# A change to a kernel

A Trainium2 kernel in raw Bass. Each change is traced through the code before it is run; then its result is given, and at the end why.

## The inputs

The reference program's inputs, by name, type and shape:

~~~text
x: float32 [4, 256, 128]
ctx_1024: float32 [4, 256, 128]
mask_1x1xSxS2_ik0: int32 [1, 1, 256, 256]
mask_BxS2_bk0: bool [4, 256]
L0_xattn_w_q: float32 [128, 128]
L0_xattn_b_q: float32 [128]
L0_xattn_w_k: float32 [128, 128]
L0_xattn_b_k: float32 [128]
L0_xattn_w_v: float32 [128, 128]
L0_xattn_b_v: float32 [128]
L0_xattn_w_o: float32 [128, 128]
L0_xattn_b_o: float32 [128]
L0_ffn_classifier_weight: float32 [40, 128]
L0_ffn_e_score_correction_bias: float32 [40]
L0_ffn_gate_up_proj: float32 [40, 128, 128]
L0_ffn_down_proj: float32 [32, 128, 64]
L1_xattn_Wq: float32 [128, 128]
L1_xattn_bq: float32 [128]
L1_xattn_Wk: float32 [128, 128]
L1_xattn_bk: float32 [128]
L1_xattn_Wo: float32 [128, 128]
L1_xattn_bo: float32 [128]
L1_ffn_scale: float32 [128]
L1_ffn_centroids: float32 [8, 128]
L1_ffn_up_w: float32 [8, 128, 512]
L1_ffn_down_w: float32 [8, 256, 128]
~~~

## The kernel

This version passes the check below. Parts that the changes do not touch are left out, as marked.

~~~python
import math
from contextlib import ExitStack
import numpy as np
import concourse.bass as bass
from concourse import mybir
F32 = mybir.dt.float32
F32R = mybir.dt.float32r
BF16 = mybir.dt.bfloat16
I32 = mybir.dt.int32
U8 = mybir.dt.uint8
ALU = mybir.AluOpType
ACT = mybir.ActivationFunctionType
AX = mybir.AxisListType
P = 128
B, S, D = 4, 256, 128
T = B * S
TILES = T // P
QT = S // P
H0, DK = 16, 8
PAIRS = H0 // 2
# ... lines 21 to 25 left out
UNITS = 16
CHUNK = UNITS * P
GROUPS, GT = 2, 512
# ... lines 29 to 37 left out
DOWN_LAG = 3
N_DENSE = GROUPS * UNITS
LOW_ON_DVE = N_DENSE - 1
HID = CHUNK // E1
BLOCKS = GT // P + E1 - 1
ROW = 264
# ... lines 44 to 48 left out
for _name, _n in (("bq", 1), ("bqr", 1), ("bk", 1), ("bkr", 1), ("wq", D), ("wqr", D), ("wk", D), ("wkr", D),
                  ("wv", D), ("wo", D), ("wq1", D), ("wk1", D), ("wo1", D), ("cls", E_ALL), ("cent", E1),
                  ("bq1", 1), ("bk1", 1), ("scale", 1)):
# ... lines 52 to 57 left out
def misc_uses():
    uses = []
    for s in range(SLOTS):
        uses += [t for t in slot_tasks(s) if t[0] in MISC_READER]
    for n in range(2 * N_DENSE):
# ... lines 63 to 87 stand in the diff
        return [("kproj", 0), ("xT", 0), ("qproj", 0), ("kproj", 1), ("xT", 1), ("qproj", 1), ("vproj", 0)]
    if s == PAIRS - 1:
        tasks.append(("vproj", 1))
    for b in range(B):
        for name, at in PREP.items():
            if b > 1 and s == PAIRS * (b - 2) + at:
# ... lines 94 to 98 left out
def tail_tasks(s, b):
    return [(name, b) for name, at in TAIL.items() if s == PAIRS * b + B_START + PAIRS + 1 + at]
def unit_tasks(n, late):
# ... lines 102 to 110 stand in the diff
    uses = misc_uses()
    k = uses.index(task)
    return sum(1 for t in uses[:k + 1] if MISC_READER[t[0]] == MISC_READER[task[0]])
def build(nc, x, ctx_t, ctx_tok, mask_q, mask_k, pad, small, rows, experts, ident, rope, sel, sort, fill, out):
    with ExitStack() as ctx:
        def sb(name, shape, dt=F32):
            return ctx.enter_context(nc.sbuf_tensor(name, shape, dt))
        def sem(name):
            return ctx.enter_context(nc.semaphore(name))
        psum = ctx.enter_context(nc.psum_tensor("psum", [P, 8, 512], F32))
        row_blocks = [nc.dram_tensor(f"row_blocks{g}", [BLOCKS * P, ROW], F32, kind="Internal").ap() for g in range(GROUPS)]
# ... lines 122 to 136 left out
        ropet = sb("ropet", [P, 4, S])
# ... lines 138 to 143 left out
        late = sb("late", [P, 4096])
# ... lines 145 to 148 left out
        xnT = sb("xnT", [P, 2, S])
        early = sb("early", [P, 6144])
# ... lines 151 to 180 left out
        cls32 = xnT
        wT = sb("wT", [P, T], BF16)
        ws0 = sb("ws0", [P, 3, 2, CHUNK], F32R)
        we = big[:, :].rearrange("p (h n) -> p h n", h=2)
        xs = sb("xs", [P, 2, T], F32R)
# ... lines 186 to 195 stand in the diff
        pT1 = [[halves[1][:, a, :].rearrange("p (k q) -> p k q", k=QT) for a in range(2)],
               [ctxn[:, :, :, :].rearrange("p a t d -> p (a t d)").rearrange("p (k q) -> p k q", k=QT), ctxnT[:, :, :]]]
        nm1 = sb("nm1", [P, 2, QT])
        sum1 = sb("sum1", [P, 2, QT])
        row_tok = late[:, 0:4 * ROW].rearrange("p (t c) -> p t c", c=ROW)
        sortc = sb("sortc", [P, SORT_COLS])
        row_blk = [t.rearrange("p (j c) -> p j c", c=ROW) for t in (
            early[:, 2560:2560 + BLOCKS * ROW],
            late[:, 4 * ROW:4 * ROW + BLOCKS * ROW])]
# ... lines 205 to 207 left out
        place_i = sb("place_i", [P, GROUPS, 4], I32)
        token_i = sb("token_i", [P, GROUPS, BLOCKS], I32)
        weight_i = sb("weight_i", [P, GROUPS, BLOCKS], I32)
# ... lines 211 to 223 left out
        so_le = so[:, 160:160 + BLOCKS * E1].rearrange("p (j e) -> p j e", e=E1)
        so_n, so_first, so_end = so[:, 248:256], so[:, 256:264], so[:, 264:272]
        so_expert = so[:, 276:276 + BLOCKS]
        in_x, in_x1, in_xrest, in_ctx0, in_ctx, in_qkw, in_small, in_ident, in_rope, in_ropek, in_mask, in_rows, in_pad, in_late = (
            sem(n) for n in ("in_x", "in_x1", "in_xrest", "in_ctx0", "in_ctx", "in_qkw", "in_small", "in_ident", "in_rope", "in_ropek",
                             "in_mask", "in_rows", "in_pad", "in_late"))
        ones_rows = sem("ones_rows")
        in_raw = [sem(f"in_raw{i}") for i in range(12)]
        scratch_k = [sem(f"scratch_k{b}") for b in range(B)]
        scratch_q = [sem(f"scratch_q{b}") for b in range(B)]
        stack_in = [sem(f"stack_in{b}") for b in range(B)]
        maxrow_in = [sem(f"maxrow_in{b}") for b in range(B)]
        out_done = sem("out_done")
        in_sort, filled, rows_out, out_rows = (sem(n) for n in ("in_sort", "filled", "rows_out", "out_rows"))
        blocks_in = [[sem(f"blocks_in{g}{c}") for c in range(2)] for g in range(GROUPS)]
        place_ready, weight_ready, token_ready = (sem(n) for n in ("place_ready", "weight_ready", "token_ready"))
        blk_u, blk_h, blk_y, blk_xhi, blk_silu, blk_hid, blk_hhi, blk_hlo, blk_out = (
            sem(n) for n in ("blk_u", "blk_h", "blk_y", "blk_xhi", "blk_silu", "blk_hid", "blk_hhi", "blk_hlo", "blk_out"))
        dve_self, pool_self, act_self = sem("dve_self"), sem("pool_self"), sem("act_self")
        misc_full, misc_dve, misc_act = sem("misc_full"), sem("misc_dve"), sem("misc_act")
        consts_ready, masks_ready, norm_stats, normed = (sem(n) for n in ("consts_ready", "masks_ready", "norm_stats", "normed"))
        maxes_read = sem("maxes_read")
        hidden_ready, up_read, nm1_ready, dve_consts, qk_ready, routed, x4_ready = (
            sem(n) for n in ("hidden_ready", "up_read", "nm1_ready", "dve_consts", "qk_ready",
                             "routed", "x4_ready"))
        last_lo_ready, csum_done = sem("last_lo_ready"), sem("csum_done")
        rw_ready, skip_normed, rms_ready, shift_ready = (
            sem(n) for n in ("rw_ready", "skip_normed", "rms_ready", "shift_ready"))
        rstd_ready, qks_ready, pool_consts, wsplit, lo_ready, acc4_ready = (
            sem(n) for n in ("rstd_ready", "qks_ready", "pool_consts", "wsplit", "lo_ready", "acc4_ready"))
        exps_done, pv_evicted, act_exp_rt, silu_ready, hi_ready, y_evicted, whi_ready, xsq_done, qhi_ready = (
            sem(n) for n in ("exps_done", "pv_evicted", "act_exp_rt", "silu_ready", "hi_ready", "y_evicted",
                             "whi_ready", "xsq_done", "qhi_ready"))
        notfull_done, scores_max, scores_exp, pv_done, gates_done, wb_done, y_done = (
            sem(n) for n in ("notfull_done", "scores_max", "scores_exp", "pv_done", "gates_done", "wb_done", "y_done"))
# ... lines 259 to 264 left out
        def small_w(name):
            return sm[:, SM[name][0]:SM[name][1]]
# ... lines 267 to 291 left out
        def _(sp):
# ... lines 293 to 296 left out
            sp.dma_start(id32[:, :], ident).then_inc(in_ident, 16)
            sp.dma_start(sm[:, 0:SMALL_QK], small[:, 0:SMALL_QK]).then_inc(in_qkw, 16)
            sp.dma_start(ctxT[:, 0:S], ctx_t[:, 0:S]).then_inc(in_ctx0, 16)
            sp.dma_start(ropet[:, 2:4, :], rope[:, 2:4, :]).then_inc(in_ropek, 16)
            sp.dma_start(maskq_i[:, 0, :, :], mask_q).then_inc(in_mask, 16)
            sp.dma_start(maskq_i[:, 1, :, :], mask_k).then_inc(in_mask, 16)
            sp.dma_start(ropet[:, 0:2, :], rope[:, 0:2, :]).then_inc(in_rope, 16)
            x_batches(1, 2, in_x1)
            sp.dma_start(ctxT[:, S:T], ctx_t[:, S:T]).then_inc(in_ctx, 16)
            sp.dma_start(sm[:, SMALL_QK:SMALL], small[:, SMALL_QK:SMALL]).then_inc(in_small, 16)
            sp.dma_start(rowb[:, :], rows.to_broadcast([P, ROWS])).then_inc(in_rows, 16)
            def late_loads():
                x_batches(2, B, in_xrest)
                sp.dma_start(sg[:, :, :], sel[:, 0:1024]).then_inc(in_late, 16)
                sp.dma_start(h32[:, :, :], sel[:, 1024:2048]).then_inc(in_late, 16)
                sp.dma_start(pad8, pad.to_broadcast([P, T])).then_inc(in_pad, 16)
                sp.dma_start(ctxk[:, :, :], ctx_tok.rearrange("(t p) d -> p t d", p=P)).then_inc(in_late, 16)
            def stack_batch(b):
# ... lines 315 to 320 left out
                def read_both(t, r, first):
                    src = qk_scratch[b, r, t].rearrange("l (d j) q -> (l d) (j q)", j=PAIRS)
                    sp.dma_start(rows_of(t, r, first), src).then_inc(stack_in[b], 16)
                def read_turned(r):
                    src = qk_scratch[b, r, 0].rearrange("l (d j) q -> l d (j q)", j=PAIRS)
                    for half in range(2):
                        sp.dma_start(rows_of(0, r, 16)[8 * half:8 * (half + 1), :], src[1 - half]).then_inc(stack_in[b], 16)
                sp.wait_ge(qks_ready, 2 * b + 1)
                write(1, scratch_k[b])
                sp.wait_ge(scratch_k[b], 32)
                if b >= 3:
                    sp.wait_ge(scores_exp, PAIRS * (b - 2))
                read_both(1, 0, 0)
                sp.wait_ge(qks_ready, 2 * b + 2)
# ... lines 335 to 338 left out
                sp.wait_ge(scratch_q[b], 32)
# ... lines 340 to 342 left out
            def maxrow_batch(b):
                sp.wait_ge(misc_dve, misc_reads(("maxT", b)))
                for r in range(2):
                    sp.dma_start(stacks[64 * r + 32:64 * r + 33, 0, b % 3, :, :].bitcast(F32),
# ... lines 347 to 352 left out
                            late_loads()
                    if name == "maxT":
                        maxrow_batch(b)
# ... lines 356 to 362 stand in the diff
                sp.dma_start(row_blk[g][:, 0:4, :], blocks_of[:, 0:4, :]).then_inc(blocks_in[g][0], 16)
                sp.dma_start(row_blk[g][:, 4:BLOCKS, :], blocks_of[:, 4:BLOCKS, :]).then_inc(blocks_in[g][1], 16)
        @block.gpsimd
        def _(pool):
# ... lines 367 to 380 left out
            def inv_sqrt(n, at):
                pool.wait_ge(norm_stats, n + 1)
                then(nc.gpsimd.tensor_scalar_add(veps[:, at, :], mv[:, at, :, 1], LN_EPS))
                nc.gpsimd.tensor_tensor(rstd[:, at, :], veps[:, at, :], half[:, 0, :], ALU.pow).then_inc(rstd_ready, 1)
# ... lines 385 to 436 left out
            def late_task(name, b):
                if name == "oproj":
                    inv_sqrt(ln_index(1, b), ln_index(1, b) % 2)
                if name in ("part0", "part1", "part2"):
                    split_routing(b, int(name[-1]))
                if name == "yT":
                    inv_sqrt_group(ln_index(2, b))
                if name == "oproj1":
                    rms_factor(b)
                if name == "skip":
                    inv_sqrt_group(ln_index(3, b))
                    skip_shift(b)
                if name == "rank":
                    pool.wait_ge(skip_normed, 2 * (b + 1))
                    if b == 0:
                        pool.wait_ge(wsplit, 24)
                    else:
# ... lines 454 to 467 stand in the diff
                        late_task(name, b)
                if n < LOW_ON_DVE:
                    pool.wait_ge(hi_ready, n + 1)
                    nc.gpsimd.tensor_tensor(hs(n)[:, 1, :], h32[:, n % 2, :], hs(n)[:, 0, :].bitcast(F32),
                                            ALU.subtract).then_inc(lo_ready, 1)
# ... lines 473 to 488 stand in the diff
            def unpack_selectors():
                act.wait_ge(in_late, 48)
                nc.scalar.copy(seln[:, 0:8, :], sg[:, :, :].rearrange("p a (b n) -> p (a b) n", n=P))
# ... lines 492 to 509 left out
            def evict(task, dst, src, bias=None):
                act.wait_ge(misc_full, misc_index(task) + 1)
                if bias is None:
                    nc.scalar.copy(dst, src).then_inc(misc_act, 1)
                else:
                    nc.scalar.activation(dst, src, ACT.Identity, bias=bias).then_inc(misc_act, 1)
            def misc_task(name, b):
                task = (name, b)
                m = misc_bank(task) if name in MISC_READER else None
                if name == "xT":
                    evict(task, xnT[:, b % 2, :], m[:, 0:S])
# ... lines 521 to 526 left out
                elif name == "ctxT":
                    evict(task, ctxnT[:, b % 2, :], m[:, 0:S])
                elif name == "logits":
                    act.wait_ge(misc_dve, misc_reads(task))
                    for t in range(QT):
                        last = nc.scalar.activation(rt_e[:, t, :], rt_s[:, t, :], ACT.Exp,
# ... lines 533 to 539 stand in the diff
                    evict(task, q1T[b][:, :, :].rearrange("p b q -> p (b q)"), m, small_w("bq1"))
                elif name in ("s1", "s1_"):
                    k = int(name == "s1_")
                    act.wait_ge(nm1_ready, 2 * b + k + 1)
                    for t in range(QT):
# ... lines 545 to 552 stand in the diff
                    act.wait_ge(shift_ready, b + 1)
                    a = int(name != "dist")
                    for t in range(QT):
# ... lines 556 to 558 left out
                elif name == "xT4":
                    act.wait_ge(misc_dve, misc_reads(task))
                    nc.scalar.activation(xsq[:, :, :], cls32[:, :, :], ACT.Square).then_inc(xsq_done, 1)
                elif name in ("xb0", "xb1", "xb2"):
                    c = int(name[-1])
                    n_cols = P * (min(4 * c + 4, BLOCKS) - 4 * c)
                    act.wait_ge(misc_full, misc_index(task) + 1)
                    if b == 1:
                        act.wait_ge(blk_u, BLOCKS)
                    nc.scalar.activation(xbT[c][:, 0, 0:n_cols], m[:, 0:n_cols], ACT.Identity,
                                         scale=small_w("scale")).then_inc(blk_xhi, 1)
# ... lines 570 to 602 left out
            for n in range(N_DENSE):
                act.wait_ge(gates_done, n + 1)
# ... lines 605 to 612 left out
                if n == UNITS + DOWN_LAG - 1:
                    act.wait_ge(y_done, UNITS)
                    nc.scalar.copy(yT[:, :], psum[:, 5, :]).then_inc(y_evicted, 1)
                for late in range(2):
                    for name, b in unit_tasks(n, late):
                        misc_task(name, b)
            hidden_high(N_DENSE - 1)
            act.wait_ge(y_done, N_DENSE)
            act.wait_ge(misc_full, misc_index(("yT", 0)) + 1)
            nc.scalar.copy(yT[:, :], psum[:, 5, :]).then_inc(y_evicted, 1)
# ... lines 623 to 629 stand in the diff
                        act.wait_ge(blk_u, n + 1)
                        if n >= 2:
                            act.wait_ge(blk_hid, n - 1)
                        nc.scalar.activation(sg[:, n % 2, 0:HID], psum[:, n % 2, 0:HID], ACT.Silu).then_inc(blk_silu, 1)
                    if 1 <= i <= BLOCKS:
                        n = BLOCKS * g + i - 1
# ... lines 636 to 642 stand in the diff
            own = [0]
            def then(ins):
                own[0] += 1
                ins.then_inc(dve_self, 1)
                dve.wait_ge(dve_self, own[0])
            def norm_begin(at, src):
                for t in range(QT):
                    last = nc.vector.bn_stats(stats[:, at, t, :], src[:, t, :])
                then(last)
                for t in range(QT):
                    last = nc.vector.bn_aggr(mv[:, at, t, :], stats[:, at, t, :])
# ... lines 654 to 702 left out
            def misc_task(name, b):
# ... lines 704 to 709 left out
                if name in ("qproj", "kproj"):
# ... lines 711 to 713 left out
                    nc.vector.scalar_tensor_tensor(rot[:, b % 2, t, 1, :], m[:, S:2 * S], small_w(names[1]),
                                                   ropet[:, 2 * t + 1, :], ALU.add,
                                                   ALU.mult).then_inc(misc_dve, 1)
                    dve.wait_ge(misc_dve, misc_reads(task))
# ... lines 718 to 725 left out
                elif name == "vproj":
# ... lines 727 to 732 left out
                    last.then_inc(misc_dve, 1)
# ... lines 734 to 736 left out
                elif name == "maxT":
                    nc.vector.tensor_copy(maxrow[:, b % 2, :], m[0:16, 0:S]).then_inc(misc_dve, 1)
                    dve.wait_ge(misc_dve, misc_reads(task))
                elif name in ("ctx0", "ctx1"):
# ... lines 741 to 743 left out
                    nc.vector.tensor_tensor(ctxn[:, b % 2, t, :].rearrange("p (h d) -> p h d", d=DK), v[:, :, 0:DK],
                                            rden[:, t, :].unsqueeze(2).to_broadcast([P, H0, DK]),
                                            ALU.mult).then_inc(misc_dve, 1)
                elif name == "oproj":
                    then(nc.vector.tensor_tensor(x_in[:, 2 * b:2 * b + 2, :], x_in[:, 2 * b:2 * b + 2, :],
                                                 rowb[:, ROW_BO:ROW_BO + D].unsqueeze(1).to_broadcast([P, QT, D]), ALU.add))
                    nc.vector.tensor_tensor(xres[:, b % 2, :, :], x_in[:, 2 * b:2 * b + 2, :],
                                            m[:, 0:QT * D].rearrange("p (t d) -> p t d", t=QT), ALU.add).then_inc(misc_dve, 1)
                    dve.wait_ge(misc_dve, misc_reads(task))
# ... lines 753 to 755 left out
                elif name == "xT2":
# ... lines 757 to 759 left out
                    nc.vector.tensor_tensor(xs[:, 1, cols], m[:, 0:S], xs[:, 0, cols].bitcast(F32),
                                            ALU.subtract).then_inc(misc_dve, 1)
                elif name == "logits":
                    then(nc.vector.tensor_copy(rt_s[:, :, :], m[:, 0:64 * QT].rearrange("p (t e) -> p t e", t=QT)[:, :, 0:E_ALL]))
                    nc.vector.tensor_reduce(rt_neg[:, :], m[:, 0:64 * QT].rearrange("p (t e) -> p t e", t=QT)[:, :, 0:E_ALL],
                                            AX.X, ALU.max, negate=True).then_inc(misc_dve, 1)
                    dve.wait_ge(misc_dve, misc_reads(task))
# ... lines 767 to 794 left out
                elif name == "wT":
                    if b == 0:
                        dve.wait_ge(pool_consts, 1)
                    nc.vector.tensor_copy(wT[0:W_PARTS * E_ROUTED, S * b:S * (b + 1)], m[0:W_PARTS * E_ROUTED, 0:S]).then_inc(misc_dve, 1)
                elif name == "yT":
                    nc.vector.tensor_tensor(acc[:, 4 * b:4 * b + 4, :], acc[:, 4 * b:4 * b + 4, :],
                                            m.rearrange("p (t d) -> p t d", t=4), ALU.add).then_inc(misc_dve, 1)
                    dve.wait_ge(misc_dve, misc_reads(task))
                    norm_begin_group(lambda t: acc[:, 4 * b + t, :])
                elif name == "norm2":
# ... lines 805 to 810 left out
                    if b == 0:
                        dve.wait_ge(in_sort, 16)
                        nc.vector.tensor_copy(before16[:, :], sortc[:, 0:P])
                    dve.wait_ge(normed, 2 * B + b + 1)
                    nc.vector.tensor_tensor(acc[:, 4 * b:4 * b + 4, :], acc[:, 4 * b:4 * b + 4, :],
                                            rowb[:, ROW_BO1:ROW_BO1 + D].unsqueeze(1).to_broadcast([P, 4, D]),
                                            ALU.add).then_inc(dve_self, 1)
                    own[0] += 1
# ... lines 819 to 824 stand in the diff
                    then(nc.vector.reciprocal(sum1[:, :, :], sum1[:, :, :]))
                    for t in range(4):
                        last = nc.vector.scalar_tensor_tensor(
                            xres[:, t // 2, t % 2, :], m[:, D * t:D * (t + 1)], sum1[:, t // 2, t % 2:t % 2 + 1],
                            acc[:, 4 * b + t, :], ALU.mult, ALU.add)
                    last.then_inc(misc_dve, 1)
                    dve.wait_ge(misc_dve, misc_reads(task))
                    norm_begin_group(lambda t: xres[:, t // 2, t % 2, :])
                elif name == "norm3":
# ... lines 834 to 836 left out
                    else:
                        dve.wait_ge(rows_out, 64)
# ... lines 839 to 844 left out
                elif name == "xT4":
                    x32 = cls32[:, :, :].rearrange("p a q -> p (a q)")
                    nc.vector.tensor_scalar(x32, m, small_w("scale"), None, ALU.mult).then_inc(misc_dve, 1)
                elif name in ("xb0", "xb1", "xb2"):
# ... lines 849 to 851 left out
                    nc.vector.scalar_tensor_tensor(xbT[c][:, 1, 0:n_cols], m[:, 0:n_cols], small_w("scale"),
                                                   xbT[c][:, 0, 0:n_cols].bitcast(F32), ALU.mult,
                                                   ALU.subtract).then_inc(misc_dve, 1)
                elif name == "dist":
# ... lines 856 to 865 left out
                    last.then_inc(misc_dve, 1)
                elif name == "rank":
# ... lines 868 to 875 left out
                    nc.vector.scalar_tensor_tensor(so_pos, so_first.unsqueeze(1).to_broadcast([P, 4, E1]), float(P), before,
                                                   ALU.mult, ALU.add).then_inc(misc_dve, 1)
                    dve.wait_ge(misc_dve, misc_reads(task))
                    then(nc.vector.tensor_tensor(so_mine, so_pos, oh16[:, 0:4, :], ALU.mult))
                    nc.vector.tensor_reduce(place_i[:, b, :], so_mine, AX.X, ALU.max).then_inc(place_ready, 1)
# ... lines 881 to 922 left out
            for n in range(N_DENSE):
# ... lines 924 to 932 left out
                for late in range(2):
                    for name, b in unit_tasks(n, late):
# ... lines 935 to 937 left out
                    nc.vector.tensor_tensor(hs(n)[:, 1, :], h32[:, n % 2, :], hs(n)[:, 0, :].bitcast(F32),
                                            ALU.subtract).then_inc(last_lo_ready, 1)
            dve.wait_ge(lo_ready, LOW_ON_DVE)
# ... lines 941 to 947 stand in the diff
                        dve.wait_ge(blk_silu, n + 1)
                        if n >= 2:
                            dve.wait_ge(blk_h, n - 1)
                        nc.vector.tensor_tensor(h32[:, n % 2, 0:HID], sg[:, n % 2, 0:HID], psum[:, n % 2, HID:2 * HID],
                                                ALU.mult).then_inc(blk_hid, 1)
                    if 1 <= i <= BLOCKS:
                        n = BLOCKS * g + i - 1
# ... lines 955 to 961 stand in the diff
                        dve.wait_ge(blocks_in[g][1], 16)
                        nc.vector.tensor_copy(token_i[:, g, :], row_blk[g][:, :, 2 * D]).then_inc(token_ready, 1)
                    if i >= 2:
                        n, j = BLOCKS * g + i - 2, i - 2
                        dve.wait_ge(blk_y, n + 1)
                        y = psum[:, 5 - n % 2, 0:2 * D]
                        then(nc.vector.tensor_tensor(row_blk[g][:, j, D:2 * D], row_blk[g][:, j, D:2 * D], y[:, D:2 * D], ALU.add))
                        nc.vector.tensor_tensor(row_blk[g][:, j, D:2 * D], row_blk[g][:, j, D:2 * D], y[:, 0:D],
                                                ALU.add).then_inc(blk_out, 1)
        @block.tensor
        def _(pe):
            uses = misc_uses()
            def claim(task):
                k = uses.index(task)
                if k >= 2:
                    prev = uses[k - 2]
                    pe.wait_ge(misc_dve if MISC_READER[prev[0]] == "dve" else misc_act, misc_reads(prev))
                return misc_bank(task)
            def mm(o, w, r, start=True, stop=True):
                return nc.tensor.matmul(o, w, r, start=start, stop=stop, skip_group_check=True)
            def split3(o, wh, wl, xh, xl, start, stop):
                mm(o, wh, xh, start, False)
                mm(o, wh, xl, False, False)
                return mm(o, wl, xh, False, stop)
            def misc_task(name, b):
# ... lines 987 to 999 left out
                elif name == "qproj":
                    pe.wait_ge(misc_act, misc_reads(("xT", b)))
# ... lines 1002 to 1021 left out
                elif name == "ctxT":
                    pe.wait_ge(misc_dve, misc_reads(("ctx1", b)))
                    for t in range(QT):
                        last = nc.tensor.transpose(m[:, P * t:P * (t + 1)], ctxn[:, b % 2, t, :], id32[:, :])
                elif name == "oproj":
                    pe.wait_ge(misc_act, misc_reads(("ctxT", b)))
# ... lines 1028 to 1034 left out
                elif name == "logits":
                    pe.wait_ge(misc_dve, misc_reads(("xT2", b)))
                    for t in range(QT):
                        last = mm(m[:, 64 * t:64 * t + E_ALL], cls32[:, b % 2, P * t:P * (t + 1)], small_w("cls"))
# ... lines 1039 to 1042 left out
                elif name == "yT":
                    pe.wait_ge(y_evicted, b + 1)
                    for t in range(4):
                        last = nc.tensor.transpose(m[:, P * t:P * (t + 1)], yT[:, P * t:P * (t + 1)], id32[:, :])
                elif name == "xT3":
# ... lines 1048 to 1050 left out
                elif name == "q1":
                    pe.wait_ge(misc_act, misc_reads(("xT3", b)))
                    last = mm(m, small_w("wq1"), xT3[b][:, :, :].rearrange("p b q -> p (b q)"))
                elif name in ("s1", "s1_"):
                    k = int(name == "s1_")
                    pe.wait_ge(misc_act, misc_reads(("q1", b)))
# ... lines 1057 to 1063 stand in the diff
                    for k in range(QT):
                        for t in range(QT):
# ... lines 1066 to 1072 stand in the diff
                            last = mm(m[:, S * a:S * (a + 1)], ctxk[:, QT * (2 * b + a) + k, :], pT1[b][a][:, k, :],
                                      k == 0, k == QT - 1)
                elif name == "oproj1":
                    pe.wait_ge(misc_act, misc_reads(("pv1", b)))
                    for t in range(4):
                        last = mm(m[:, D * t:D * (t + 1)], q1T[b][:, t // 2, P * (t % 2):P * (t % 2 + 1)], small_w("wo1"))
                elif name == "xT4":
# ... lines 1080 to 1082 left out
                elif name in ("xb0", "xb1", "xb2"):
                    c = int(name[-1])
                    pe.wait_ge(blocks_in[b][min(c, 1)], 16)
                    for j in range(4 * c, min(4 * c + 4, BLOCKS)):
                        last = nc.tensor.transpose(m[:, P * (j - 4 * c):P * (j - 4 * c + 1)], row_blk[b][:, j, 0:D], id32[:, :])
                elif name == "rank":
                    pe.wait_ge(misc_dve, misc_reads(("dist", b)))
                    last = mm(m[:, 0:5 * E1], before16[:, :], oh16[:, :, :].rearrange("p t e -> p (t e)"), True, False)
                    for t in range(4):
                        last = mm(m[:, E1 * (t + 1):5 * E1], all16[:, :], oh16[:, t, :].unsqueeze(1).to_broadcast([P, 4 - t, E1]),
                                  False, t == 3)
                elif name == "dist":
# ... lines 1095 to 1110 left out
            for s in range(SLOTS):
# ... lines 1112 to 1150 left out
                if t >= 1 and t % 2 == 0:
# ... lines 1152 to 1154 left out
                    if quad % QUADS == 0:
                        pe.wait_ge(misc_dve, misc_reads(("vproj", pb)))
# ... lines 1157 to 1169 left out
                if s == PAIRS + 2:
                    pe.wait_ge(consts_ready, 1)
                    mm(psum[:, BANK_NOTFULL, 0:E1], ones[:, :], c2[:, 1, :]).then_inc(csum_done, 1)
            def down(n):
                g, u = n // UNITS, n % UNITS
                pe.wait_ge(hi_ready, n + 1)
                if n < LOW_ON_DVE:
                    pe.wait_ge(lo_ready, n + 1)
                else:
                    pe.wait_ge(last_lo_ready, n - LOW_ON_DVE + 1)
                if u == 0 and n > 0:
                    pe.wait_ge(y_evicted, g)
                if n == 0:
                    pe.wait_ge(pv_evicted, 2 * B)
                cols = slice(P * u, P * (u + 1))
                split3(psum[:, 5, :], ws0[:, 2, 0, cols], ws0[:, 2, 1, cols], hs(n)[:, 0, :], hs(n)[:, 1, :],
                       u == 0, u == UNITS - 1).then_inc(y_done, 1)
            for n in range(N_DENSE):
                g, u = n // UNITS, n % UNITS
                toks = slice(GT * g, GT * (g + 1))
                if u == 0:
                    pe.wait_ge(misc_dve, misc_reads(("xT2", 2 * g + 1)))
# ... lines 1192 to 1200 left out
                split3(psum[:, 2 + n % 2, :], up[:, 0, :], up[:, 1, :], xs[:, 0, toks], xs[:, 1, toks],
                       True, True).then_inc(gates_done, 1)
                for task in unit_tasks(n, 0):
                    misc_task(*task)
                if n >= DOWN_LAG:
                    down(n - DOWN_LAG)
                if u == 0:
                    pe.wait_ge(misc_dve, misc_reads(("wT", 2 * g + 1)))
                    if n == 0:
                        pe.wait_ge(pv_evicted, 2 * B - 1)
                if n >= 1:
                    pe.wait_ge(hidden_ready, n)
# ... lines 1213 to 1220 stand in the diff
                    weight_i[0:1, g, :], engines=(mybir.EngineType.PE,), min_val=0, max_val=(E1 - 1) * EXPERT_W,
                    skip_runtime_bounds_check_because="clamped to the last expert where it is stored")[1]
            def block_up(g, j, at):
                n = BLOCKS * g + j
                pe.wait_ge(misc_dve, misc_reads((f"xb{j // 4}", g)))
                if n == 0:
                    pe.wait_ge(hidden_ready, N_DENSE)
# ... lines 1228 to 1230 left out
                wh, wl = (we[:, l, bass.ds(at, UP_W)] for l in range(2))
                xh, xl = (xbT[j // 4][:, l, P * (j % 4):P * (j % 4 + 1)] for l in range(2))
                mm(psum[:, n % 2, :], xh, wh, True, False)
                mm(psum[:, n % 2, :], xh, wl, False, False)
                mm(psum[:, n % 2, :], xl, wh, False, True).then_inc(blk_u, 1)
# ... lines 1236 to 1242 left out
            def block_down(n, at):
                pe.wait_ge(blk_hlo, n + 1)
                if n == 0:
                    pe.wait_ge(y_evicted, GROUPS)
                if n >= 2:
                    pe.wait_ge(blk_out, n - 1)
                y = psum[:, 5 - n % 2, :]
                w = we[:, :, UP_W:][:, :, bass.ds(at, DOWN_W)]
                for k in range(2):
# ... lines 1252 to 1269 stand in the diff
def rope_tables():
    inv = (1.0 / 10000.0 ** (np.arange(0, DK, 2, dtype=np.float32) / DK)).astype(np.float32)
    f = np.arange(S, dtype=np.float32)[None, :] * np.concatenate([inv, inv])[:, None]
    cos, sin = np.cos(f), np.sin(f)
    sign = np.array([-1.0] * (DK // 2) + [1.0] * (DK // 2), np.float32)[:, None]
    one = np.stack([cos / math.sqrt(DK), sign * sin / math.sqrt(DK), cos, sign * sin], axis=1)
    return np.tile(np.repeat(one, PAIRS, axis=0), (2, 1, 1)).astype(np.float32)
SORT_FULL, SORT_LESS, SORT_BLOCK = P, P + 32, P + 96
SORT_TOKEN = SORT_BLOCK + BLOCKS * E1
SORT_COLS = SORT_TOKEN + 4
def sort_tables():
    m = np.zeros((P, SORT_COLS), np.float32)
    m[:, 0:P] = np.triu(np.ones((P, P)), 1)
    m[:, SORT_FULL:SORT_FULL + 32] = np.tile(P * np.arange(4), E1)
    m[:, SORT_LESS:SORT_LESS + 64] = np.tril(np.ones((E1, E1)), -1).reshape(-1)
    m[:, SORT_BLOCK:SORT_BLOCK + BLOCKS * E1] = np.repeat(np.arange(BLOCKS), E1)
    m[:, SORT_TOKEN:] = P * np.arange(4)[None, :] + np.arange(P)[:, None]
    return m
def selectors():
    m = np.zeros((P, UNITS, P), np.float32)
    for u in range(UNITS):
# ... lines 1291 to 1294 left out
def kernel(x, ctx_1024, mask_1x1xSxS2_ik0, mask_BxS2_bk0, L0_xattn_w_q, L0_xattn_b_q, L0_xattn_w_k, L0_xattn_b_k,
# ... lines 1296 to 1303 left out
    heads = DK * np.arange(H0).reshape(PAIRS, 2).T
    plain = (heads[:, None, :] + np.arange(DK)[None, :, None]).reshape(-1)
    turned = (heads[:, None, :] + swap[None, :, None]).reshape(-1)
    wq, wk, bq, bk = a(L0_xattn_w_q), a(L0_xattn_w_k), a(L0_xattn_b_q), a(L0_xattn_b_k)
    small = np.concatenate([
        bq[plain][:, None], bq[turned][:, None], bk[plain][:, None], bk[turned][:, None], wq[plain].T, wq[turned].T,
        wk[plain].T, wk[turned].T, a(L0_xattn_w_v).T, a(L0_xattn_w_o).T, a(L1_xattn_Wq).T, a(L1_xattn_Wk).T,
        a(L1_xattn_Wo).T, a(L0_ffn_classifier_weight).T, a(L1_ffn_centroids).T, a(L1_xattn_bq)[:, None],
        a(L1_xattn_bk)[:, None], a(L1_ffn_scale)[:, None]], axis=1)
    rows = np.concatenate([a(L0_xattn_b_v), a(L0_xattn_b_o), a(L1_xattn_bo), a(L0_ffn_e_score_correction_bias)])[None]
    gu = a(L0_ffn_gate_up_proj)[:E_ROUTED].reshape(E_ROUTED, 2, 64, D)
    up1 = a(L1_ffn_up_w).reshape(E1, D, 2, CHUNK // E1)
    experts = np.stack([
        gu[:, 0].transpose(2, 0, 1).reshape(D, CHUNK),
        gu[:, 1].transpose(2, 0, 1).reshape(D, CHUNK),
        a(L0_ffn_down_proj).transpose(0, 2, 1).reshape(UNITS, P, D).transpose(1, 0, 2).reshape(P, CHUNK),
        *np.concatenate([up1[:, :, ::-1].transpose(1, 0, 2, 3).reshape(D, E1, UP_W),
                         a(L1_ffn_down_w).reshape(E1, 2, P, D).transpose(2, 0, 1, 3).reshape(P, E1, DOWN_W)],
                        axis=2).reshape(P, 3, CHUNK).transpose(1, 0, 2)], axis=1)
    mask = a(mask_1x1xSxS2_ik0)[0, 0]
    arrays = {
        "x": a(x).reshape(T, D), "ctx_t": a(ctx_1024).reshape(T, D).T, "ctx_tok": a(ctx_1024).reshape(T, D),
# ... lines 1326 to 1332 stand in the diff
    out = nc.dram_tensor("out", (T, D), F32, kind="ExternalOutput").ap()
    build(nc, *aps, out)
    result = run(nc, [arrays], core_ids=[0])
    return result.results[0]["out"].reshape(B, S, D)
~~~

## The check

Each version is built for the chip and then run in the instruction-level simulator with its race detector on. The run must end, and the outputs must be finite and agree with the reference within bounds. A version can fail by a data race, a semaphore race, a deadlock, NaN or inf, wrong values, a read of memory that it has not written, or a refusal by the build. The simulator fills memory that was never written with NaN and refuses most reads of bytes that still belong to an earlier tile.

## Change 1, to the kernel above

~~~diff
--- before.py
+++ after.py
@@ -63,25 +63,27 @@
         uses += [t for t in unit_tasks(n // 2, n % 2) if t[0] in MISC_READER]
     for g in range(GROUPS):
         for at in range(2 * (BLOCKS + 2)):
-            uses += [t for t in block_tasks(g, at) if t[0] in MISC_READER]
+            uses += [t for t in block_tasks(g, "pe", at) if t[0] in MISC_READER]
     return uses
 MISC_READER = {
     "xT": "act", "qproj": "dve", "kproj": "dve", "vproj": "dve", "maxT": "dve", "ctx0": "dve",
     "ctx1": "dve", "ctxT": "act", "oproj": "dve", "xT2": "dve", "logits": "dve", "wT": "dve", "yT": "dve",
-    "k1proj": "act", "xT3": "act", "q1": "act", "s1": "act", "s1_": "act", "pT": "act", "pT_": "act", "pv1": "act",
+    "k1proj": "act", "xT3": "act", "q1": "act", "s1": "act", "s1_": "act", "pT": "act", "pT_": "dve", "pv1": "act",
     "oproj1": "dve", "xT4": "dve", "dist": "dve", "rank": "dve",
     "xb0": "dve", "xb1": "dve", "xb2": "dve",
 }
 PREP = {"norm0": 8, "kproj": 9, "xT": 9, "qproj": 10, "vproj": 12}
 TAIL = {"ctx0": 0, "ctx1": 0, "ctxT": 1, "oproj": 2, "norm": 4, "xT2": 5, "logits": 6, "route": 7, "route1": 8,
         "route2": 9, "part0": 9, "part1": 10, "part2": 11, "wT": 13}
-SECOND = {"yT": 6, "k1proj": 7, "norm2": 7, "xT3": 9, "q1": 10, "s1": 11, "s1_": 11, "pT": 13, "pT_": 13, "pv1": 14,
-          "oproj1": 16, "norm3": 17, "skip": 18, "xT4": 19, "dist": 21, "rank": 24, "rows0": 27, "rows1": 28, "rows2": 29,
-          "rows3": 30}
-BESIDE_BLOCKS = ({"yT": 0, "norm2": 0, "xb0": 0, "k1proj": 0, "xT3": 0, "q1": 1, "s1": 1, "s1_": 1, "xb1": 3, "pT": 3,
-                  "pT_": 3, "pv1": 4, "oproj1": 4, "norm3": 5, "xb2": 5, "skip": 6, "xT4": 7, "dist": 7, "rank": 9, "rows0": 9,
-                  "rows1": 9, "rows2": 9, "rows3": 9},
-                 {"xb0": 0, "xb1": 1, "xb2": 3})
+SECOND = {"yT": 7, "norm2": 9, "xT3": 11, "q1": 13, "s1": 15, "s1_": 15, "pT": 17, "pT_": 17, "pv1": 19, "oproj1": 21,
+          "norm3": 23, "skip": 24, "xT4": 25, "dist": 27, "rank": 29}
+KEYS_AT = (5, 6)
+ENGINES = ("pe", "act", "dve", "pool")
+BESIDE_BLOCKS = ({"yT": (0, 0, 0, 0), "norm2": (0, 0, 0, 0), "xT3": (0, 0, 0, 0), "q1": (0, 0, 0, 0), "xb0": (0, 0, 0, 0),
+                  "s1": (0, 0, 0, 0), "s1_": (0, 0, 0, 0), "pT": (1, 0, 0, 0), "pT_": (2, 0, 0, 0), "pv1": (2, 1, 1, 1),
+                  "oproj1": (3, 3, 1, 1), "xb1": (3, 3, 3, 3), "norm3": (3, 3, 3, 3), "skip": (4, 4, 4, 4), "xT4": (8, 8, 8, 8),
+                  "dist": (10, 10, 10, 10), "rank": (12, 12, 12, 12), "xb2": (13, 13, 13, 13), "rows": (12, 12, 12, 12)},
+                 {"xb0": (0, 0, 0, 0), "xb1": (1, 1, 1, 1), "xb2": (3, 3, 3, 3)})
 def slot_tasks(s):
     tasks = []
     if s == 0:
@@ -102,9 +104,11 @@
     g, u = n // UNITS, n % UNITS
     if g == 0:
         return [task for b in range(B) for task in tail_tasks(SLOTS + u, b)] if late else []
-    return [(name, 0) for name, at in SECOND.items() if at == 2 * u + late]
-def block_tasks(g, at):
-    return [(name, g if name.startswith("xb") else 1) for name, when in BESIDE_BLOCKS[g].items() if when == at]
+    return [("k1proj", b) for b in range(GROUPS) if KEYS_AT[b] == 2 * u + late] + [
+        (name, 0) for name, at in SECOND.items() if at == 2 * u + late]
+def block_tasks(g, engine, at):
+    k = ENGINES.index(engine)
+    return [(name, g if name.startswith("xb") else 1) for name, when in BESIDE_BLOCKS[g].items() if when[k] == at]
 def misc_index(task):
     return misc_uses().index(task)
 def misc_reads(task):
@@ -186,10 +190,10 @@
         sg = early[:, 0:1024].rearrange("p (n t) -> p n t", n=2)
         h32 = early[:, 1024:2048].rearrange("p (n t) -> p n t", n=2)
         yT = early[:, 2048:2560]
-        k1T = ropet[:, 0:2, :]
+        k1T = [ropet[:, 0:2, :], ropet[:, 2:4, :]]
         halves = [t.rearrange("p (n t) -> p n t", n=2) for t in (early[:, 3584:4608], early[:, 4608:5632])]
         xT3 = [t.rearrange("p (n q) -> p n q", n=2) for t in (early[:, 2560:3072], wT[:, :].bitcast(F32))]
-        q1T = [early[:, 3072:3584].rearrange("p (n q) -> p n q", n=2), ropet[:, 2:4, :]]
+        q1T = [early[:, 3072:3584].rearrange("p (n q) -> p n q", n=2), xnT]
         sm1 = [[halves[0][:, a, :].rearrange("p (t k) -> p t k", t=QT) for a in range(2)],
                [maskb[:, :, :, :].rearrange("p a t k -> p (a t k)").bitcast(F32).rearrange("p (t k) -> p t k", t=QT),
                 x_in[:, 0:4, :].rearrange("p t d -> p (t d)").rearrange("p (t k) -> p t k", t=QT)]]
@@ -356,7 +360,10 @@
             sp.dma_start(sortc[:, :], sort).then_inc(in_sort, 16)
             sp.wait_ge(exps_done, A_SLOTS)
             for g in range(GROUPS):
-                sp.dma_start(row_blocks[g], fill.to_broadcast([BLOCKS * P, ROW])).then_inc(filled, 16)
+                for j in range(BLOCKS):
+                    sp.wait_ge(gates_done, UNITS * g + j + 1)
+                    sp.dma_start(row_blocks[g][P * j:P * (j + 1), :].rearrange("(a r) c -> a (r c)", a=16),
+                                 fill.rearrange("(a r) c -> a (r c)", a=16)).then_inc(filled, 16)
             for g in range(GROUPS):
                 sp.wait_ge(rows_out, 64 * (g + 1))
                 blocks_of = row_blocks[g].rearrange("(j p) c -> p j c", p=P)
@@ -454,14 +461,20 @@
                         pool.wait_ge(rows_out, 64)
                     nc.gpsimd.tensor_tensor(row_tok[:, :, D:2 * D], xres[:, :, :, :].rearrange("p a t d -> p (a t) d"),
                                             xn[:, :, :, :].rearrange("p a t d -> p (a t) d"), ALU.add).then_inc(acc4_ready, 1)
-                if name.startswith("rows"):
-                    t = int(name[-1])
-                    if t == 0:
-                        pool.wait_ge(filled, 16 * GROUPS)
-                        pool.wait_ge(acc4_ready, b + 1)
-                        pool.wait_ge(place_ready, b + 1)
-                    nc.gpsimd.indirect_dma_start(row_blocks[b], bass.IndirectOffsetOnAxis(ap=place_i[:, b, t:t + 1], axis=0),
+            def rows_to_blocks(g):
+                pool.wait_ge(filled, 16 * BLOCKS * (g + 1))
+                pool.wait_ge(acc4_ready, g + 1)
+                pool.wait_ge(place_ready, g + 1)
+                for t in range(4):
+                    nc.gpsimd.indirect_dma_start(row_blocks[g], bass.IndirectOffsetOnAxis(ap=place_i[:, g, t:t + 1], axis=0),
                                                  row_tok[:, t, :], None).then_inc(rows_out, 16)
+            def block_out(g, j):
+                if j == 0:
+                    pool.wait_ge(token_ready, g + 1)
+                pool.wait_ge(blk_out, BLOCKS * g + j + 1)
+                nc.gpsimd.indirect_dma_start(out, bass.IndirectOffsetOnAxis(ap=token_i[:, g, j:j + 1], axis=0),
+                                             row_blk[g][:, j, D:2 * D], None, bounds_check=T - 1,
+                                             oob_is_err=False).then_inc(out_rows, 16)
             for n in range(N_DENSE):
                 for late in range(2):
                     for name, b in unit_tasks(n, late):
@@ -473,16 +486,19 @@
                     if wi < 24 and n % 2 == 1:
                         split_weights(wi)
                         wi += 1
+            rows_to_blocks(0)
             for at in range(2 * (BLOCKS + 2)):
-                for name, b in block_tasks(0, at):
-                    late_task(name, b)
-            for g in range(GROUPS):
-                pool.wait_ge(token_ready, g + 1)
-                for j in range(BLOCKS):
-                    pool.wait_ge(blk_out, BLOCKS * g + j + 1)
-                    nc.gpsimd.indirect_dma_start(out, bass.IndirectOffsetOnAxis(ap=token_i[:, g, j:j + 1], axis=0),
-                                                 row_blk[g][:, j, D:2 * D], None, bounds_check=T - 1,
-                                                 oob_is_err=False).then_inc(out_rows, 16)
+                for name, b in block_tasks(0, "pool", at):
+                    if name == "rows":
+                        rows_to_blocks(1)
+                    else:
+                        late_task(name, b)
+                if at >= 7 and at % 2 == 1 and (at - 7) // 2 < BLOCKS:
+                    block_out(0, (at - 7) // 2)
+            for j in range(BLOCKS - 1, BLOCKS):
+                block_out(0, j)
+            for j in range(BLOCKS):
+                block_out(1, j)
             pool.wait_ge(out_rows, 16 * GROUPS * BLOCKS)
         @block.scalar
         def _(act):
@@ -533,7 +549,7 @@
                                                     bias=rt_neg[:, t:t + 1], accum_out=rt_sum[:, t:t + 1])
                     last.then_inc(act_exp_rt, 1)
                 elif name == "k1proj":
-                    evict(task, k1T[:, :, :].rearrange("p b k -> p (b k)"), m, small_w("bk1"))
+                    evict(task, k1T[b].rearrange("p b k -> p (b k)"), m, small_w("bk1"))
                 elif name == "xT3":
                     evict(task, xT3[b][:, :, :].rearrange("p b q -> p (b q)"), m)
                 elif name == "q1":
@@ -545,8 +561,8 @@
                         last = nc.scalar.activation(sm1[b][k][:, t, :], m[:, S * t:S * (t + 1)], ACT.Exp,
                                                     bias=nm1[:, k, t:t + 1], accum_out=sum1[:, k, t:t + 1])
                     last.then_inc(misc_act, 1)
-                elif name in ("pT", "pT_"):
-                    evict(task, pT1[b][int(name == "pT_")], m.rearrange("p (k q) -> p k q", k=QT))
+                elif name == "pT":
+                    evict(task, pT1[b][0], m.rearrange("p (k q) -> p k q", k=QT))
                 elif name == "pv1":
                     evict(task, q1T[b][:, :, :].rearrange("p b q -> p (b q)"), m)
                 elif name in ("dist", "rank"):
@@ -623,7 +639,7 @@
             act.wait_ge(hidden_ready, N_DENSE)
             for g in range(GROUPS):
                 for i in range(BLOCKS + 2):
-                    for name, b in block_tasks(g, 2 * i):
+                    for name, b in block_tasks(g, "act", 2 * i):
                         misc_task(name, b)
                     if i < BLOCKS:
                         n = BLOCKS * g + i
@@ -636,7 +652,7 @@
                         act.wait_ge(blk_h, n + 1)
                         nc.scalar.copy(hbT[:, n % 2, 0, :, :], psum[:, 2 + n % 2, 0:HID].rearrange("p (k q) -> p k q", k=2)
                                        ).then_inc(blk_hhi, 1)
-                    for name, b in block_tasks(g, 2 * i + 1):
+                    for name, b in block_tasks(g, "act", 2 * i + 1):
                         misc_task(name, b)
         @block.vector
         def _(dve):
@@ -819,6 +835,8 @@
                 elif name in ("s1", "s1_"):
                     nc.vector.tensor_reduce(nm1[:, int(name == "s1_"), :], m.rearrange("p (t k) -> p t k", t=QT), AX.X,
                                             ALU.max, negate=True).then_inc(nm1_ready, 1)
+                elif name == "pT_":
+                    nc.vector.tensor_copy(pT1[b][1], m.rearrange("p (k q) -> p k q", k=QT)).then_inc(misc_dve, 1)
                 elif name == "oproj1":
                     dve.wait_ge(misc_act, misc_reads(("pv1", b)))
                     dve.wait_ge(dve_self, own[0])
@@ -941,7 +959,7 @@
             dve.wait_ge(y_done, N_DENSE)
             for g in range(GROUPS):
                 for i in range(BLOCKS + 2):
-                    for name, b in block_tasks(g, 2 * i):
+                    for name, b in block_tasks(g, "dve", 2 * i):
                         misc_task(name, b)
                     if i < BLOCKS:
                         n = BLOCKS * g + i
@@ -955,7 +973,7 @@
                         dve.wait_ge(blk_hhi, n + 1)
                         nc.vector.tensor_tensor(hbT[:, n % 2, 1, :, :], psum[:, 2 + n % 2, 0:HID].rearrange("p (k q) -> p k q", k=2),
                                                 hbT[:, n % 2, 0, :, :].bitcast(F32), ALU.subtract).then_inc(blk_hlo, 1)
-                    for name, b in block_tasks(g, 2 * i + 1):
+                    for name, b in block_tasks(g, "dve", 2 * i + 1):
                         misc_task(name, b)
                     if i == 2:
                         dve.wait_ge(blocks_in[g][0], 16)
@@ -1057,7 +1075,7 @@
                     pe.wait_ge(consts_ready, 1)
                     mm(m, ones16, padneg[0:1, 2 * b + k, :].unsqueeze(1).to_broadcast([1, QT, S]), True, False)
                     for t in range(QT):
-                        last = mm(m[:, S * t:S * (t + 1)], q1T[b][:, k, P * t:P * (t + 1)], k1T[:, k, :], False, t == QT - 1)
+                        last = mm(m[:, S * t:S * (t + 1)], q1T[b][:, k, P * t:P * (t + 1)], k1T[b][:, k, :], False, t == QT - 1)
                 elif name in ("pT", "pT_"):
                     a = int(name == "pT_")
                     pe.wait_ge(misc_act, misc_reads(("s1_" if a else "s1", b)))
@@ -1066,7 +1084,8 @@
                             last = nc.tensor.transpose(m[:, S * k + P * t:S * k + P * (t + 1)],
                                                        sm1[b][a][:, t, P * k:P * (k + 1)], id32[:, :])
                 elif name == "pv1":
-                    pe.wait_ge(misc_act, misc_reads(("pT_", b)))
+                    pe.wait_ge(misc_act, misc_reads(("pT", b)))
+                    pe.wait_ge(misc_dve, misc_reads(("pT_", b)))
                     pe.wait_ge(in_late, 48)
                     for a in range(2):
                         for k in range(QT):
@@ -1213,8 +1232,6 @@
                 mm(psum[:, 4, :], seln[:, u, :], wT[:, toks]).then_inc(wb_done, 1)
                 for task in unit_tasks(n, 1):
                     misc_task(*task)
-            for n in range(N_DENSE - DOWN_LAG, N_DENSE):
-                down(n)
             def weights_of(g):
                 pe.wait_ge(weight_ready, g + 1)
                 return nc.values_load_multi_w_load_instructions(
@@ -1252,18 +1269,21 @@
                     mm(y[:, 0:2 * D], hbT[:, n % 2, 0, k, :], w[:, :, D * k:D * (k + 1)], k == 0, False)
                     last = mm(y[:, 0:D], hbT[:, n % 2, 1, k, :], w[:, 0, D * k:D * (k + 1)], False, k == 1)
                 last.then_inc(blk_y, 1)
+            for n in range(N_DENSE - DOWN_LAG, N_DENSE - 1):
+                down(n)
+            weight_at = weights_of(0)
+            down(N_DENSE - 1)
             for g in range(GROUPS):
-                weight_at = None
+                if g == 1:
+                    weight_at = weights_of(1)
                 for i in range(BLOCKS + 2):
-                    for task in block_tasks(g, 2 * i):
+                    for task in block_tasks(g, "pe", 2 * i):
                         misc_task(*task)
-                    if i == 0:
-                        weight_at = weights_of(g)
                     if i < BLOCKS:
                         block_up(g, i, weight_at[i])
                     if 1 <= i <= BLOCKS:
                         hidden_turned(BLOCKS * g + i - 1)
-                    for task in block_tasks(g, 2 * i + 1):
+                    for task in block_tasks(g, "pe", 2 * i + 1):
                         misc_task(*task)
                     if i >= 2:
                         block_down(BLOCKS * g + i - 2, weight_at[i - 2])
@@ -1326,7 +1346,7 @@
         "mask_q": mask.reshape(QT, P, S).transpose(1, 0, 2), "mask_k": mask.T.reshape(QT, P, S).transpose(1, 0, 2),
         "pad": a(mask_BxS2_bk0).reshape(1, T), "small": small, "rows": rows, "experts": experts,
         "ident": np.eye(P, dtype=np.float32), "rope": rope_tables(), "sel": selectors(),
-        "sort": sort_tables(), "fill": np.where(np.arange(ROW) == 2 * D, 4.0 * T, 0.0).astype(np.float32)[None]}
+        "sort": sort_tables(), "fill": np.tile(np.where(np.arange(ROW) == 2 * D, 4.0 * T, 0.0).astype(np.float32), (P, 1))}
     arrays = {k: np.ascontiguousarray(v) for k, v in arrays.items()}
     nc = bacc.Bacc("TRN2", target_bir_lowering=False, num_devices=1)
     aps = [nc.dram_tensor(k, v.shape, mybir.dt.from_np(v.dtype), kind="ExternalInput").ap() for k, v in arrays.items()]
~~~

### Trace

**1. The hunks in order.**
- `MISC_READER` and schedules: `pT_` moves from act to dve. `SECOND` is respaced and `k1proj` becomes two tasks at 5 and 6. `BESIDE_BLOCKS` gets one position per engine.
- `k1T` is now a list over `ropet[:,0:2]` and `ropet[:,2:4]`; `q1T[1]` moves to `xnT`, which is also `cls32`.
- SP: 2 fill DMAs become 22, each behind `gates_done`, all incrementing `filled`.
- Pool: `rows_to_blocks` and `block_out`, with waits on `filled`, `acc4_ready`, `place_ready`, `token_ready`, `blk_out`.
- ACT and DVE: the `pT_` eviction moves, and block loops use per-engine positions.
- PE: `k1T[b]`, the `pv1` waits, `weights_of(0)` before `down(31)`.
- `fill` becomes a [128, 264] array.

**2. Order of misc reads.** BLOCKS = 4+8-1 = 11. In block group 0, PE's uses run yT, xT3, q1, xb0, s1, s1_, pT, pT_, pv1, oproj1, xb1, xT4, dist, rank, xb2. DVE positions give yT, xb0, pT_, oproj1, xb1, xT4, dist, rank, xb2, the same relative order. ACT gives xT3, q1, s1, s1_, pT, pv1, also the same. Counts from `misc_reads` therefore match.

**3. Can the offset positions deadlock?** DVE takes `pT_` at 0 while PE issues it at 2. Before that PE needs only `block_up(0,0)` and `pT`, neither waiting on DVE's block 0 work. ACT takes `pT` at 0 and then silu 0; `block_up(0,0)` is issued before `pT`, so `blk_u` reaches 1. ACT `pv1` at 1 needs PE at 2, which waits on `pT` and `pT_`, both reached. DVE `oproj1` at 1 needs PE at 3, after `hidden_turned(0)`; DVE already issued `blk_hid` 1 at i=0. The printed waits close without a cycle.

**4. Pool order.** `rows_to_blocks(0)` needs `place_ready` 1 from rank(0) at position 29, n=30. DVE's norm3(1) needs `rows_out` 64, issued before the block loop. `block_out(0,0)` at 7 needs DVE i=2; `block_out(0,2)` at 11 needs DVE i=4. `rows_to_blocks(1)` at 12 needs DVE rank(1) at 12, i=6. Positions 7 to 25 cover j=0..9, then j=10 follows, then group 1. SP's group 1 load comes after `rows_out` 128. No cycle.

**5. `k1T[1]` in `ropet[:,2:4]`.** Last readers are the attention projections on DVE, counted by `misc_dve` and claimed by PE for later bank uses long before n=18. ACT evicts k1proj only after `misc_full`, so that overwrite closes. `s1` reads `k1T[b]` after waiting for q1(b), a later ACT increment than both k1proj evictions.

**6. `q1T[1]` in `xnT`.** ACT writes it after PE has done q1(1), behind dist(0), the last PE reader of `cls32` for b=0. ACT's own square read of `cls32` raises `xsq_done`, for which PE's dist(0) waits. xT4(1) on DVE overwrites it only after its `misc_full`, behind oproj1(1). Whether hidden DVE dist lines read `cls32` is left out; PE's rank(0) waits `misc_dve` of dist(0) anyway.

**7. `pT_` on DVE.** The operand is one 512-word fp32 PSUM bank into a [P,2,256] SBUF view: legal. `pv1` waits `misc_act` for `pT` and `misc_dve` for `pT_`. Prior PE readers of `ctxnT` precede the PE transpose that raises `misc_full`. Closed.

**8. PE weights.** `weights_of(0)` waits `weight_ready` 1, tied to rank(0) by its place; the incrementing line is left out. DVE asks for `y_done` 32 only after its dense loop, so `down(31)` coming later does not close a loop visibly. xb1 at 3 precedes `block_up` 4 at i=4; xb2 at 13 (i=6) precedes block 8.

**9. Fill shapes.** Each DMA covers 128 rows as 16 × 2112 words on both sides, and 11 cover 1408 = `BLOCKS * P` rows. SP's last gate is `gates_done` 16+10+1 = 27, under 32. Memory coverage is complete.

**10. Who can satisfy the wait on `filled`?** SP issues, with no wait on `filled` in between:
`sp.wait_ge(gates_done, UNITS * g + j + 1)` and `.then_inc(filled, 16)`.
Group 0's eleven add 176; group 1's eleven, behind `gates_done` 17 to 27, bring 352. Pool asks
`pool.wait_ge(filled, 16 * BLOCKS * (g + 1))`, which is 176 for g=0. The old line asked for 16·GROUPS = 32, the full total of its two DMAs, so no partial count existed.

Does anything hold group 1's fills until group 0's have landed? `gates_done` is raised by PE matmuls, and no printed PE wait up to gate 27 concerns `filled`. The only waiter on `filled` is Pool, after its dense loop. Ten group 0 fills plus one group 1 fill also make 176.

Does sitting on one SP queue save it? The Trainium skill's DMA page ("Two DMAs through the same engine are not ordered") says issue order gives no completion order. Its section on the increment of 16 warns that two DMAs in flight on one semaphore let a later DMA's early completions fill the earlier one's count, and asks for one semaphore per in-flight slot. So the 176 wait does not prove group 0 filled.

**11. What follows the wait.** `indirect_dma_start(row_blocks[g], ...)` writes rows of `row_blocks[0]`. A group 0 fill not proven landed writes the same DRAM rows, so a real token row could be overwritten by fill. By time this is unlikely, since `gates_done` 11 is about twenty units earlier, but it is not an ordering. The visible discipline elsewhere is different: `blocks_in[g][c]`, `scratch_k[b]`, `in_raw[i]` and `maxrow_in[b]` are split, and `in_late` is asked for at 48, its total.

**12. Is `rows_out` alike?** 64 is waited for while group 1's scatters add 64 more. Those scatters follow Pool's own `rows_out` ≥ 64 in rank(1), so they cannot stand in for group 0. Closed, in contrast with `filled`. `out_rows` is waited for only at its total, 352, which also closes.

**13. Weighing.** Schedules, aliases and shapes close on the printed lines. The remaining fault is the partial count 176 on `filled` with later, unordered increments pending. It is met first as a semaphore race at Pool's wait in `rows_to_blocks(0)`; the DRAM overlap is its consequence. The forecast is a semaphore race. The doubt is whether the detector treats DMAs of one queue as ordered.

Verdict before the run: it fails with a semaphore race (chance of passing: 35 in 100).

### Result

The version failed with a semaphore race.

~~~text
SemaphoreRace: Pool (I-474) waits for semaphore $145 filled >= 176, which can be met by SP (I-157) (incremented it to 16), SP (I-159) (incremented it to 32), SP (I-161) (incremented it to 48), SP (I-163) (incremented it to 64), SP (I-165) (incremented it to 80), SP (I-167) (incremented it to 96), SP (I-169) (incremented it to 112), SP (I-171) (incremented it to 128), SP (I-173) (incremented it to 144), SP (I-175) (incremented it to 160), SP (I-177) (incremented it to 176) and also by SP (I-179) (incremented it to 192), SP (I-181) (incremented it to 208), SP (I-183) (incremented it to 224), SP (I-185) (incremented it to 240), SP (I-187) (incremented it to 256), SP (I-189) (incremented it to 272), SP (I-191) (incremented it to 288), SP (I-193) (incremented it to 304), SP (I-195) (incremented it to 320), SP (I-197) (incremented it to 336), SP (I-199) (incremented it to 352): on hardware the
~~~

## Trying a fix

Step 10 found this fault. Pool (I-474) waits for `filled >= 176`. SP (I-157) to SP (I-177) are group 0's eleven fills, and SP (I-179) to SP (I-199) are group 1's uncounted ones. The message is cut after "on hardware the". Each group needs its own semaphore.

~~~diff
--- before.py
+++ after.py
@@ -239,5 +239,6 @@
         maxrow_in = [sem(f"maxrow_in{b}") for b in range(B)]
         out_done = sem("out_done")
-        in_sort, filled, rows_out, out_rows = (sem(n) for n in ("in_sort", "filled", "rows_out", "out_rows"))
+        in_sort, rows_out, out_rows = (sem(n) for n in ("in_sort", "rows_out", "out_rows"))
+        filled = [sem(f"filled{g}") for g in range(GROUPS)]
         blocks_in = [[sem(f"blocks_in{g}{c}") for c in range(2)] for g in range(GROUPS)]
         place_ready, weight_ready, token_ready = (sem(n) for n in ("place_ready", "weight_ready", "token_ready"))
@@ -364,5 +365,5 @@
                     sp.wait_ge(gates_done, UNITS * g + j + 1)
                     sp.dma_start(row_blocks[g][P * j:P * (j + 1), :].rearrange("(a r) c -> a (r c)", a=16),
-                                 fill.rearrange("(a r) c -> a (r c)", a=16)).then_inc(filled, 16)
+                                 fill.rearrange("(a r) c -> a (r c)", a=16)).then_inc(filled[g], 16)
             for g in range(GROUPS):
                 sp.wait_ge(rows_out, 64 * (g + 1))
@@ -463,5 +464,5 @@
                                             xn[:, :, :, :].rearrange("p a t d -> p (a t) d"), ALU.add).then_inc(acc4_ready, 1)
             def rows_to_blocks(g):
-                pool.wait_ge(filled, 16 * BLOCKS * (g + 1))
+                pool.wait_ge(filled[g], 16 * BLOCKS)
                 pool.wait_ge(acc4_ready, g + 1)
                 pool.wait_ge(place_ready, g + 1)
~~~

Each `filled[g]` receives only its group's eleven increments of 16, so 176 is its full total and no later fill can stand in for an earlier one. The waits on `rows_out` and `out_rows` stay ordered as they are. One more semaphore is allocated, which likely fits. The main risk is a second fault that this one hid, in the moved buffers or the per-engine positions, where some lines are left out. Chance of passing: 77 in 100.

The patched version passed the check.

The run confirms that no `filled[g]` wait can now be met by the other group's fills, and that no second fault shows in this check; it was not run on a chip. The patch cures the fault. It adds no wait, so the 22 spaced fills stay free to overlap, and it gives up only one more semaphore. The per-engine positions, moved buffers and DVE's `pT_` passed together; none was tested alone.

## Why change 1 failed

The deciding rule is on the Trainium skill's DMA page: with two DMAs in flight on one semaphore, a later one's engine completions can fill the earlier one's count. An uncounted increment that can stand in for a counted one is safe only if it is ordered after the wait or after the counted increments. The original kernel shared `filled` too, but waited for its total. A chip is exposed as well: a late fill could overwrite scattered token rows. The long gap before Pool's wait makes this unlikely (not run).

The trace in hindsight. The forecast was right, and steps 10 and 11 decided it. Step 3 is false in "neither waiting on DVE's block 0 work": `block_up` waits for `misc_reads((f"xb{j // 4}", g))`, which is DVE's xb0 at position 0, and `pT` waits for ACT's `s1`, which needs DVE's `nm1_ready`. DVE issues both before `pT_`, so the no-cycle finding stands. Steps 3, 6 and 8 lean on left-out lines (`hidden_turned`, the dist readers, the `weight_ready` increment). The result settles step 13's doubt for this wait: the detector does not treat the increments of these SP DMAs on `filled` as landing in issue order. The patched version's pass also supports, in the simulator, the closed schedules and aliases.

To carry over. When several DMAs share one semaphore and a wait asks for less than their total, check that something holds the later DMAs until the wait is met or the counted ones have completed; issue order on one queue does not, and a semaphore per group waited for at its full total removes the need.
